# A change to a kernel

A Trainium2 kernel in raw Bass. Each change is traced through the code before it is run; then its result is given, and at the end why.

## The inputs

From the reference program:

~~~python
kernel_name = 'mk_vit_tower_d1_tok_img768_r4_6ebbcb'
~~~

The reference program's inputs, by name, type and shape:

~~~text
x: float32 [32, 3, 96, 96]
L0_tok_W: float32 [192, 768]
L0_tok_b: float32 [192]
L0_attn_w_norm1: float32 [192]
L0_attn_W_in: float32 [384, 192]
L0_attn_W_gate: float32 [384, 192]
L0_attn_W_xproj: float32 [128, 384]
L0_attn_W_dt: float32 [384, 96]
L0_attn_b_dt: float32 [384]
L0_attn_A_log: float32 [384, 16]
L0_attn_D_skip: float32 [384]
L0_attn_W_out: float32 [192, 384]
L0_attn_w_ffn_norm: float32 [192]
L0_attn_W_up: float32 [512, 192]
L0_attn_W_gate_ffn: float32 [512, 192]
L0_attn_W_down: float32 [192, 512]
L0_ffn_scale: float32 [192]
L0_ffn_gate_w: float32 [16, 192]
L0_ffn_gate_b: float32 [16]
L0_ffn_w1: float32 [16, 192, 384]
L0_ffn_b1: float32 [16, 384]
L0_ffn_w2: float32 [16, 192, 192]
L0_ffn_b2: float32 [16, 192]
~~~

## The kernel

This version passes the check below. Parts that the changes do not touch are left out, as marked.

~~~python
from contextlib import ExitStack
import numpy as np
import concourse.bass as bass
import concourse.mybir as mybir
F32 = mybir.dt.float32
F32R = mybir.dt.float32r
I32 = mybir.dt.int32
ALU = mybir.AluOpType
ACT = mybir.ActivationFunctionType
AX = mybir.AxisListType
P = 128
IMAGES, TOKENS_PER_IMAGE = 32, 36
CHUNK_IMAGES = 8
CHUNKS = IMAGES // CHUNK_IMAGES
T = CHUNK_IMAGES * TOKENS_PER_IMAGE
# ... lines 16 to 19 left out
NJ = INNER // P
NF = FFN_DIM // P
D8 = P // STATES
GROUPS_PER_BLOCK = P // D8
PAIRS = EXPERTS // 2
UNITS = 3 * PAIRS
PAIR_COLS = 6 * P
STEPS_PER_BLOCK = GROUPS_PER_BLOCK // 2
SCAN_STEPS = NJ * STEPS_PER_BLOCK
# ... lines 29 to 31 left out
MIX_ROWS = 32 + EXPERTS
# ... lines 33 to 39 left out
        self.sem, self.per_chunk, self.unit = semaphore, per_chunk, unit
    def at(self, chunk, k):
        return (chunk * self.per_chunk + k) * self.unit
def after_first(chunk):
    return not isinstance(chunk, int)
def schedule():
    pre = [("embed", 0), ("center", 0), ("variance", 0), ("scale", 0)]
    pre += [("inproj", j) for j in range(NJ)]
    pre += [("xproj", 0), ("delta", 0), ("broadcast", 0), ("log1p", 0), ("split", 0)]
    post = [("outproj", 0), ("variance2", 0), ("scale2", 0)] + [("ffn", k) for k in range(NF)]
    post += [("down", 0), ("center3", 0), ("variance3", 0), ("scale3", 0), ("topk", 0), ("weights", 0)]
    scan = []
    for i in range(SCAN_STEPS):
        j, r = divmod(i, STEPS_PER_BLOCK)
        if r == 2 and j + 1 < NJ:
# ... lines 55 to 64 stand in the diff
        pieces.append([("linear", u), ("mix", u)] + ([("down", u - 2)] if u % 2 and u > 2 else []))
    pieces.append([("scale", UNITS - 1)])
    pieces.append([("down", UNITS - 1), ("finish", 0)])
    out, half = [], 0
    for s in pre + scan + post:
        count = PIECES_BEFORE.get(s, 0)
        if s == ("scale3", 0):
            count = len(pieces)
        for _ in range(min(count, len(pieces))):
            out += [("B",) + p for p in pieces.pop(0)]
        if s in SPLIT_BEFORE:
            out.append(("prologue", "split_w1", half))
            half += 1
        out.append(("A",) + s)
    assert half == 2 * PAIRS
    return out
PIECES_BEFORE = {("center", 0): 2, ("variance", 0): 2, ("scale", 0): 3, ("inproj", 0): 2, ("inproj", 1): 1,
# ... lines 82 to 89 stand in the diff
              identity, out_main, out_rest):
    ORDER = schedule()
    UNITS_BEFORE_SCAN = sum(s[1] == "linear" for s in ORDER[:ORDER.index(("A", "scan", 0))])
    assert UNITS_BEFORE_SCAN == sum(s[1] == "gate" for s in ORDER[:ORDER.index(("A", "scan", 0))])
    with ExitStack() as ctx:
        def sb(name, shape, dt=F32):
            return ctx.enter_context(nc.sbuf_tensor(name, shape, dt))
# ... lines 97 to 110 left out
        w2 = sb("w2", [P, UNITS, HIDDEN])
        b2 = sb("b2", [EXPERTS, HIDDEN])
        vec = sb("vec", [P, vectors.shape[1]])
        decay = sb("decay", [P, NJ * GROUPS_PER_BLOCK])
        pick_unit = sb("pick_unit", [MIX_ROWS, UNITS, P], F32R)
        pick_group = sb("pick_group", [P, 2 * 4, P], F32R)
# ... lines 117 to 122 left out
        at, first = {}, 0
        for name, n in (("embed_b", 2), ("norm1", 2), ("norm2", 2), ("norm3", 2), ("dt_b", NJ),
                        ("skip", NJ), ("b1_gate", UNITS), ("b1_linear", UNITS)):
            at[name] = first
            first += n
        def col(name, k):
            return vec[:, at[name] + k:at[name] + k + 1]
# ... lines 130 to 142 left out
        b_all = sb("b_all", [P, T])
        c_all = sb("c_all", [P, T])
        sp_exp = sb("sp_exp", [P, NJ, T])
        dt = sb("dt", [P, NJ, T])
        u = sb("u", [P, NJ, T])
        y = sb("y", [P, NJ, T])
        ffn = sb("ffn", [P, NF, T])
# ... lines 150 to 156 stand in the diff
        t_in = sb("t_in", [P, 2, T])
        t_high = sb("t_high", [P, 2, T], F32R)
        t_low = sb("t_low", [P, 2, T], F32R)
        base = sb("base", [P, 2, T])
        logits = sb("logits", [RT, 3, EXPERTS + 4])
        replaced = sb("replaced", [RT, 3, EXPERTS + 4])
# ... lines 163 to 169 left out
        HALF = PAIR_COLS // 2
        w1 = sb("w1", [P, 2, 3, PAIR_COLS], F32R)
        scratch = sb("scratch", [P, 9 * T])
        w1_raw = scratch[:, 0:3 * 2 * HALF].rearrange("p (b a n) -> p b a n", b=3, a=2)
# ... lines 174 to 179 left out
        pa = ctx.enter_context(nc.psum_tensor("pa", [P, 3, 512], F32))
# ... lines 181 to 185 left out
        load_late = signal("load_late", 0)
        constants = signal("constants", 0)
        in_halved = signal("in_halved", 0)
        bias_raised = signal("bias_raised", 0)
        picks_rounded = signal("picks_rounded", 0)
        decay_exp = signal("decay_exp", 0)
        decay_ready = signal("decay_ready", 0)
        w1_raw_in = [signal(f"w1_raw_in{k}", 0) for k in range(3)]
# ... lines 194 to 216 left out
        bc_ready = signal("bc_ready", 2)
        pe_dt = signal("pe_dt", NJ)
        v_abs = signal("v_abs", NJ)
        v_max = signal("v_max", NJ)
# ... lines 221 to 223 left out
        dt_high = signal("dt_high", NJ)
        dt_low = signal("dt_low", NJ)
        u_high = signal("u_high", NJ)
        u_low = signal("u_low", 2 * NJ)
        pe_dt_all = signal("pe_dt_all", 2 * SCAN_STEPS)
        pe_u_all = signal("pe_u_all", SCAN_STEPS)
        decayed = signal("decayed", 2 * SCAN_STEPS)
        bx_ready = signal("bx_ready", SCAN_STEPS)
        scanned = signal("scanned", SCAN_STEPS)
        read_out = signal("read_out", SCAN_STEPS)
        pe_y = signal("pe_y", SCAN_STEPS)
# ... lines 235 to 254 left out
        pe_gate = signal("pe_gate", UNITS)
        pe_linear = signal("pe_linear", UNITS)
        pe_weight = signal("pe_weight", UNITS)
        gate_copied = signal("gate_copied", UNITS)
        linear_copied = signal("linear_copied", UNITS)
        gate_min = signal("gate_min", UNITS)
        linear_clip = signal("linear_clip", UNITS)
        g_tanh_ready = signal("g_tanh_ready", UNITS)
        gate_act = signal("gate_act", UNITS)
        glu_ready = signal("glu_ready", UNITS)
        hid_ready = signal("hid_ready", UNITS)
        pe_hid = signal("pe_hid", UNITS // 2)
# ... lines 267 to 269 left out
        def run(engine, steps):
            for phase, step, i in ORDER:
                if phase == "A" and step in steps:
                    steps[step](0, i)
                elif phase == "prologue" and step in steps:
                    steps[step](i)
            with engine.Fori(1, CHUNKS) as c:
                for phase, step, i in ORDER:
                    name = step if phase == "A" else "experts_" + step
                    if phase != "prologue" and name in steps:
                        steps[name](c if phase == "A" else c - 1, i)
            for phase, step, i in ORDER:
                if phase == "B" and "experts_" + step in steps:
                    steps["experts_" + step](CHUNKS - 1, i)
        raw_state = result[0:64, 0, 0:2 * P].rearrange("p (k n) -> p k n", k=2)
        raw_group = hid[:, :, :].rearrange("p a t -> p (a t)")[:, 0:8 * P].rearrange("p (q n) -> p q n", q=8)
        raw_unit = [tile[0:MIX_ROWS, :, :].rearrange("p a t -> p (a t)")[:, 0:8 * P].rearrange("p (n m) -> p n m", n=8)
                    for tile in (b_x, state, read)]
        def scan_slot(i, k):
            j, r = divmod(i, STEPS_PER_BLOCK)
            q, pair = divmod(r, 2)
            return j, q, 2 * pair + k
        def over_images(ap):
            return ap.rearrange("p (n l) -> p n l", n=CHUNK_IMAGES)[:, :, 1:TOKENS_PER_IMAGE]
        def twice(ap):
            return ap.unsqueeze(1).to_broadcast([P, 2, T])
        EMBED_LOADS = ((w_embed[:, :, :], embed_w), (vec[:, :], vectors), (mean_ones[:, :], ones_mean),
# ... lines 297 to 299 left out
                     (w_dt[:, :], dt_w), (decay[:, :], decay_log), (raw_group, group_pick),
                     (sum_channel[:, :, :], channel_sum))
        LATE_LOADS = ((w_out[:, :, :], out_w), (w_ffn[:, :, :], ffn_w), (w_ffn_rest[:, :, :], ffn_w_rest),
                      (w_down[:, :, :], ffn_down), (w_router[:, :], router_w),
                      (w_router_rest[:, :], router_w_rest), (b_router[:, :], router_b),
                      (w2[:, :, :], expert_w2), (b2[:, :], expert_b2),
# ... lines 306 to 320 stand in the diff
                        sp.dma_start(w1_store[e], w1[:, e % 2, :, :].bitcast(F32)).then_inc(w1_stored[e % 2].sem, 16)
                    for k in range(2):
                        sp.wait_ge(w1_stored[k].sem, 16 * PAIRS // 2)
                    for k in range(2):
                        sp.dma_start(w1[:, k, :, :].bitcast(F32), w1_store[k]).then_inc(w1_in[k].sem, 16)
            def embed(c, _):
                if after_first(c):
                    sp.wait_ge(pe_embed.sem, pe_embed.at(c - 1, 2))
                    sp.dma_start(x_patch[:, :, :], patches[c]).then_inc(patches_in.sem, 16)
            def experts_linear(c, un):
                e = un // 3
                if un % 3 == 2 and (e + 2 < PAIRS or after_first(c)):
                    sp.wait_ge(pe_linear.sem, pe_linear.at(c, un + 1))
                    sp.dma_start(w1[:, e % 2, :, :].bitcast(F32), w1_store[(e + 2) % PAIRS]).then_inc(w1_in[e % 2].sem, 16)
            def experts_finish(c, _):
                sp.wait_ge(result_part.sem, result_part.at(c, 1))
                sp.dma_start(out_main[c], result[:, 0, :]).then_inc(stored.sem, 16)
                sp.wait_ge(result_part.sem, result_part.at(c, 3))
                sp.dma_start(out_rest[c], result[0:REST, 1, :]).then_inc(stored.sem, 16)
            for dst, src in EMBED_LOADS[0:1]:
                sp.dma_start(dst, src).then_inc(load_embed.sem, 16)
            sp.dma_start(x_patch[:, :, :], patches[0]).then_inc(patches_in.sem, 16)
            for dst, src in EMBED_LOADS[1:]:
# ... lines 344 to 349 stand in the diff
                     "experts_linear": experts_linear, "experts_finish": experts_finish})
            sp.wait_ge(stored.sem, 2 * 16 * CHUNKS)
        @block.tensor
        def _(pe):
            def mm(out, lhsT, rhs, start, stop):
                return nc.tensor.matmul(out, lhsT, rhs, start=start, stop=stop)
            def embed(c, _):
                if not after_first(c):
                    pe.wait_ge(load_embed.sem, 16 * len(EMBED_LOADS))
                pe.wait_ge(patches_in.sem, patches_in.at(c, 1))
                if after_first(c):
                    pe.wait_ge(mix_copied.sem, mix_copied.at(c - 1, 1))
                    pe.wait_ge(root_steps.sem, root_steps.at(c - 1, 2 * ROOT_STEPS + 1))
                for m in range(2):
                    for k in range(KP):
                        last = mm(pa[:, m, 0:T], w_embed[:, k, m * P:(m + 1) * P], x_patch[:, k, :],
                                  k == 0, k == KP - 1)
                    last.then_inc(pe_embed.sem, 1)
            def feature_mean(bank, x, done):
                mm(pa[:, bank, 0:T], mean_ones[:, :], x[:, 0, :], True, False)
                mm(pa[:, bank, 0:T], mean_ones[0:REST, :], x[0:REST, 1, :], False, True).then_inc(done.sem, 1)
            def center(c, _):
                if after_first(c):
# ... lines 373 to 375 left out
            def token_means(bank):
                for i in range(3):
                    o = pa[0:RT, bank, i:i + 1]
                    mm(o, squares[:, 0, RT * i:RT * (i + 1)], mean_ones[:, 0:1], True, False)
                    last = mm(o, squares[0:REST, 1, RT * i:RT * (i + 1)], mean_ones[0:REST, 0:1], False, True)
                last.then_inc(pe_var.sem, 1)
            def spread_roots(c, n, banks):
                pe.wait_ge(root_steps.sem, root_steps.at(c, ROOT_STEPS * n))
                for k, bank in enumerate(banks):
                    last = mm(pa[:, bank, 0:T], ones[0:RT, :],
# ... lines 386 to 392 left out
            def two_tiles(bank, w, w_rest, which, m, done):
                mm(pa[:, bank, 0:T], w[:, which, m * P:(m + 1) * P], normed[:, 0, :], True, False)
                mm(pa[:, bank, 0:T], w_rest[:, which, m * P:(m + 1) * P], normed[0:REST, 1, :],
                   False, True).then_inc(done.sem, 1)
            def inproj(c, j):
                if j == 0:
                    if not after_first(c):
# ... lines 400 to 408 left out
            def xproj(c, _):
                pe.wait_ge(z_ready.sem, z_ready.at(c, NJ))
                for j in range(NJ):
                    last = mm(pa[:, 0, 0:T], w_xproj[:, j, :], z[:, j, :], j == 0, j == NJ - 1)
                last.then_inc(pe_xproj.sem, 1)
            def delta(c, _):
                pe.wait_ge(dt_in_ready.sem, dt_in_ready.at(c, 1))
                for j in range(NJ):
                    if j == 2:
                        pe.wait_ge(bc_copied.sem, bc_copied.at(c, 1))
                    mm(pa[:, (j + 1) % 3, 0:T], w_dt[:, j * P:(j + 1) * P], dt_in[:, :],
                       True, True).then_inc(pe_dt.sem, 1)
            def broadcast(c, _):
                if not after_first(c):
                    pe.wait_ge(picks_rounded.sem, 1)
                pe.wait_ge(bc_high.sem, bc_high.at(c, 1))
                pe.wait_ge(bc_low.sem, bc_low.at(c, 1))
                for k in range(2):
# ... lines 427 to 444 stand in the diff
                    pe.wait_ge(gate_copied.sem, gate_copied.at(c - 1, UNITS_BEFORE_SCAN))
                    pe.wait_ge(linear_copied.sem, linear_copied.at(c - 1, UNITS_BEFORE_SCAN))
                if i % STEPS_PER_BLOCK == 0:
# ... lines 448 to 456 stand in the diff
                elif i % STEPS_PER_BLOCK == 0:
                    pe.wait_ge(y_ready.sem, y_ready.at(c, i // STEPS_PER_BLOCK))
                pe.wait_ge(read_out.sem, read_out.at(c, i + 1))
                for k in range(2):
                    _, q, b = scan_slot(i, k)
                    last = mm(pa[32 * b:32 * b + 32, 2, 0:T], sum_channel[:, q, :],
                              read[:, i % 2, k * T:(k + 1) * T], q == 0, q == 3)
                last.then_inc(pe_y.sem, 1)
# ... lines 465 to 472 stand in the diff
                        last = mm(pa[:, m, 0:T], w_out[:, j, m * P:(m + 1) * P], y[:, j, :], j == 0, j == NJ - 1)
                last.then_inc(pe_out.sem, 1)
            def variance2(c, _):
                pe.wait_ge(squared.sem, squared.at(c, 2))
                token_means(2)
            def scale2(c, _):
# ... lines 479 to 491 left out
            def down(c, _):
                pe.wait_ge(ffn_ready.sem, ffn_ready.at(c, NF))
                for m in range(2):
                    for k in range(NF):
                        last = mm(pa[:, 1 + m, 0:T], w_down[:, k, m * P:(m + 1) * P], ffn[:, k, :],
                                  k == 0, k == NF - 1)
                last.then_inc(pe_down.sem, 1)
            def center3(c, _):
                pe.wait_ge(h1_ready.sem, h1_ready.at(c, 1))
                feature_mean(0, h0, pe_mean)
            def variance3(c, _):
                pe.wait_ge(squared.sem, squared.at(c, 3))
                token_means(1)
            def scale3(c, _):
                spread_roots(c, 3, (0, 2))
            def topk(c, _):
                pe.wait_ge(t_ready.sem, t_ready.at(c, 2))
                for i in range(3):
                    o = pa[0:RT, 2, EXPERTS * i:EXPERTS * (i + 1)]
                    mm(o, t_in[:, 0, RT * i:RT * (i + 1)], w_router[:, :], True, False)
                    mm(o, t_in[0:REST, 1, RT * i:RT * (i + 1)], w_router_rest[:, :], False, False)
# ... lines 513 to 518 stand in the diff
                                               ident[0:RT, 0:RT])
                last.then_inc(pe_mix.sem, 1)
            def experts_start(c, _):
                pe.wait_ge(mix_copied.sem, mix_copied.at(c, 1))
                pe.wait_ge(mix_high.sem, mix_high.at(c, 1))
                pe.wait_ge(mix_low.sem, mix_low.at(c, 1))
                pe.wait_ge(t_high_ready.sem, t_high_ready.at(c, 1))
                pe.wait_ge(t_low_ready.sem, t_low_ready.at(c, 1))
                mm(pb[:, SUM, 0:T], b2[:, 0:P], mix_w[:, :], True, False)
                mm(pb[0:REST, SUM_REST, 0:T], b2[:, P:HIDDEN], mix_w[:, :], True, False)
            def experts_up(bank, e, first):
# ... lines 530 to 532 left out
                mm(o, w[:, 0, :], t_high[:, 0, :], True, False)
                mm(o, w[:, 1, :], t_high[:, 0, :], False, False)
                mm(o, w[:, 0, :], t_low[:, 0, :], False, False)
                mm(o, w[:, 2, :], t_high[:, 1, :], False, False)
                return mm(o, w[0:REST, 2, :], t_low[0:REST, 1, :], False, True)
            def experts_gate(c, un):
                e, k = divmod(un, 3)
# ... lines 540 to 544 left out
            def experts_linear(c, un):
                e, k = divmod(un, 3)
# ... lines 547 to 549 left out
            def experts_scale(c, un):
                if un:
                    pe.wait_ge(hid_ready.sem, hid_ready.at(c, un))
                mm(pb[:, WEIGHT, 0:T], pick_unit[:, un, :], mix_parts[:, :], True, True).then_inc(pe_weight.sem, 1)
            def experts_down(c, v):
                pe.wait_ge(hid_ready.sem, hid_ready.at(c, v + 1))
                for un in (v - 1, v):
                    mm(pb[:, SUM, 0:T], w2[:, un, 0:P], hid[:, un % 4, :], False, un == UNITS - 1)
                for k, un in enumerate((v - 1, v)):
                    last = mm(pb[k * REST:(k + 1) * REST, SUM_REST, 0:T], w2[:, un, P:HIDDEN],
                              hid[:, un % 4, :], un == 1, un >= UNITS - 2)
                last.then_inc(pe_hid.sem, 1)
            run(pe, {
                "embed": embed, "center": center, "variance": variance, "scale": scale, "inproj": inproj,
                "xproj": xproj, "delta": delta, "broadcast": broadcast,
                "scan": expand,
                "collect": collect, "outproj": outproj, "variance2": variance2, "scale2": scale2,
                "ffn": ffn_up, "down": down, "center3": center3, "variance3": variance3, "scale3": scale3, "topk": topk,
# ... lines 568 to 571 left out
        def _(act):
            def activate(out, in_, func, **kw):
                return nc.scalar.activation(out, in_, func, **kw)
            def embed(c, _):
                if after_first(c):
                    act.wait_ge(base_ready.sem, base_ready.at(c - 1, 2))
                for m in range(2):
                    act.wait_ge(pe_embed.sem, pe_embed.at(c, m + 1))
                    activate(h0[:, m, :], pa[:, m, 0:T], ACT.Identity, bias=col("embed_b", m)).then_inc(embedded.sem, 1)
            def center(c, _):
                act.wait_ge(is_centered.sem, is_centered.at(c, 1))
                activate(squares[:, :, :], centered[:, :, :], ACT.Square).then_inc(squared.sem, 1)
            def inproj(c, j):
# ... lines 585 to 587 left out
                activate(gate_tanh[:, j % 2, :], pa[:, (2 * j + 1) % 3, 0:T], ACT.Tanh, scale=0.5)\
                    .then_inc(tanh_ready.sem, 1)
            def xproj(c, _):
                act.wait_ge(pe_xproj.sem, pe_xproj.at(c, 1))
                activate(dt_in[:, :], pa[0:DT_RANK, 0, 0:T], ACT.Copy).then_inc(dt_in_ready.sem, 1)
                act.wait_ge(bc_copied.sem, bc_copied.at(c, 1))
                activate(bc_parts[0:32, :], bc[:, :], ACT.Copy).then_inc(bc_high.sem, 1)
            def delta(c, _):
                for j in range(NJ):
                    act.wait_ge(pe_dt.sem, pe_dt.at(c, j + 1))
                    activate(sp_exp[:, j, :], pa[:, (j + 1) % 3, 0:T], ACT.Abs, bias=col("dt_b", j))\
                        .then_inc(v_abs.sem, 1)
                act.wait_ge(v_abs.sem, v_abs.at(c, NJ))
                activate(sp_exp[:, :, :], sp_exp[:, :, :], ACT.Exp, scale=-1.0).then_inc(exp_ready.sem, 1)
            def broadcast(c, _):
                for k, tile in enumerate((b_all, c_all)):
                    act.wait_ge(pe_bc.sem, pe_bc.at(c, k + 1))
                    activate(tile[:, :], pa[:, 1 + k, 0:T], ACT.Copy).then_inc(bc_ready.sem, 1)
            def split(c, j):
                act.wait_ge(poly.sem, poly.at(c, POLY_STEPS * (j + 1)))
                activate(dt_rows[0:P // 2, j, 0, :], dt[0:P // 2, j, :], ACT.Copy)
                activate(dt_rows[P // 2:P, j, 1, :], dt[P // 2:P, j, :], ACT.Copy).then_inc(dt_high.sem, 1)
# ... lines 610 to 615 stand in the diff
                    act.wait_ge(decay_ready.sem, 1)
                if i >= 2:
                    act.wait_ge(scanned.sem, scanned.at(c, i - 1))
                for k in range(2):
                    j, q, b = scan_slot(i, k)
                    group = GROUPS_PER_BLOCK * j + 4 * b + q
                    act.wait_ge(pe_dt_all.sem, pe_dt_all.at(c, 2 * i + k + 1))
                    activate(over_images(a_bar[:, i % 2, k * T:(k + 1) * T]), over_images(pa[:, k, 0:T]), ACT.Exp,
                             scale=decay[:, group:group + 1]).then_inc(decayed.sem, 1)
            def split_w1(n):
                e, half = divmod(n, 2)
                cols = slice(half * HALF, (half + 1) * HALF)
                act.wait_ge(w1_raw_in[n % 3].sem, 16 * (n // 3 + 1))
                if e >= 2:
                    act.wait_ge(w1_stored[e % 2].sem, 16 * (e // 2))
                activate(w1[:, e % 2, 0, cols], w1_raw[:, n % 3, 0, :], ACT.Copy)
                activate(w1[:, e % 2, 2, cols], w1_raw[:, n % 3, 1, :], ACT.Copy).then_inc(w1_high_done.sem, 1)
            def variance2(c, _):
                act.wait_ge(y1_ready.sem, y1_ready.at(c, 2))
                activate(squares[:, :, :], y1[:, :, :], ACT.Square).then_inc(squared.sem, 1)
            def ffn_gate_tanh(c, k):
# ... lines 637 to 639 left out
                activate(gate_tanh[:, k % 2, :], pa[:, (2 * k) % 3, 0:T], ACT.Tanh, scale=0.5).then_inc(ffn_tanh.sem, 1)
            def center3(c, _):
                act.wait_ge(is_centered.sem, is_centered.at(c, 2))
                activate(squares[:, :, :], centered[:, :, :], ACT.Square).then_inc(squared.sem, 1)
            def scale3(c, _):
                if after_first(c):
                    act.wait_ge(pe_linear.sem, pe_linear.at(c - 1, UNITS))
                act.wait_ge(t_ready.sem, t_ready.at(c, 2))
                activate(t_high[:, :, :], t_in[:, :, :], ACT.Copy).then_inc(t_high_ready.sem, 1)
            def topk(c, _):
                act.wait_ge(route_steps.sem, route_steps.at(c, 6))
                activate(route[:, :, :], route[:, :, :], ACT.Exp).then_inc(route_exp.sem, 1)
            def weights(c, _):
                act.wait_ge(pe_mix.sem, pe_mix.at(c, 1))
                activate(mix_w[:, :], pa[0:EXPERTS, 0, 0:T], ACT.Copy).then_inc(mix_copied.sem, 1)
                if after_first(c):
                    act.wait_ge(pe_weight.sem, pe_weight.at(c - 1, UNITS))
                act.wait_ge(mix_copied.sem, mix_copied.at(c, 1))
                activate(mix_parts[0:EXPERTS, :], mix_w[:, :], ACT.Copy).then_inc(mix_high.sem, 1)
            def experts_gate(c, un):
# ... lines 660 to 662 left out
                activate(g_raw, pb[:, GATE, 0:T], ACT.Identity, bias=col("b1_gate", un)).then_inc(gate_copied.sem, 1)
            def experts_linear(c, un):
# ... lines 665 to 667 left out
                activate(l_raw, pb[:, LINEAR, 0:T], ACT.Identity, bias=col("b1_linear", un))\
                    .then_inc(linear_copied.sem, 1)
            def experts_mix(c, un):
                act.wait_ge(gate_min.sem, gate_min.at(c, un + 1))
                if un:
                    act.wait_ge(gate_act.sem, gate_act.at(c, un))
                activate(g_tanh, g_min[un % 2], ACT.Tanh, scale=ALPHA / 2).then_inc(g_tanh_ready.sem, 1)
            act.wait_ge(load_ssm.sem, 16 * len(SSM_LOADS))
            activate(decay[:, :], decay[:, :], ACT.Exp).then_inc(decay_exp.sem, 1)
# ... lines 677 to 683 stand in the diff
                "experts_linear": experts_linear, "experts_mix": experts_mix})
        @block.vector
        def _(dve):
            def center(c, _):
                dve.wait_ge(embedded.sem, embedded.at(c, 2))
                dve.wait_ge(pe_mean.sem, pe_mean.at(c, 1))
                dve.tensor_tensor(centered[:, :, :], h0[:, :, :], twice(pa[:, 2, 0:T]), ALU.subtract)\
                    .then_inc(is_centered.sem, 1)
            def roots(c, n, bank, ln_eps, rms_eps):
# ... lines 693 to 696 left out
                dve.tensor_scalar(x[:, 0:3], v, ln_eps, None, ALU.add)
                dve.tensor_scalar(x[:, 3:6], v, 1.0 + rms_eps, ln_eps * rms_eps, ALU.mult, ALU.add)\
# ... lines 699 to 702 left out
                dve.tensor_scalar(r.bitcast(I32), bits, -1.0, ROOT_GUESS, ALU.mult, ALU.add)\
                    .then_inc(root_steps.sem, 1)
                for k in range(3):
                    dve.wait_ge(root_steps.sem, root_steps.at(c, step + 3 * k + 3))
                    dve.scalar_tensor_tensor(s, r, -0.5, r, ALU.mult, ALU.mult).then_inc(root_steps.sem, 1)
                    dve.wait_ge(root_steps.sem, root_steps.at(c, step + 3 * k + 4))
                    dve.tensor_tensor(s, s, x, ALU.mult).then_inc(root_steps.sem, 1)
                    dve.wait_ge(root_steps.sem, root_steps.at(c, step + 3 * k + 5))
                    dve.scalar_tensor_tensor(r, s, 1.5, r, ALU.add, ALU.mult).then_inc(root_steps.sem, 1)
                dve.wait_ge(root_steps.sem, root_steps.at(c, step + 12))
                dve.tensor_tensor(diag[:, :, :], ident[0:RT, 0:RT].unsqueeze(1).to_broadcast([RT, 6, RT]),
                                  r.unsqueeze(2).to_broadcast([RT, 6, RT]), ALU.mult).then_inc(root_steps.sem, 1)
            def variance(c, _):
                roots(c, 1, 2, 1e-5, 1e-6)
            def scale(c, _):
                dve.wait_ge(pe_root.sem, pe_root.at(c, 1))
                dve.tensor_tensor(y1[:, :, :], centered[:, :, :], twice(pa[:, 0, 0:T]), ALU.mult)\
                    .then_inc(y1_ready.sem, 1)
                for m in range(2):
                    dve.scalar_tensor_tensor(normed[:, m, :], centered[:, m, :], col("norm1", m),
                                             pa[:, 1, 0:T], ALU.mult, ALU.mult).then_inc(norm_ready.sem, 1)
            def inproj(c, j):
                dve.wait_ge(tanh_ready.sem, tanh_ready.at(c, j + 1))
                dve.scalar_tensor_tensor(z[:, j, :], gate_tanh[:, j % 2, :], 1.0, pa[:, (2 * j) % 3, 0:T],
                                         ALU.add, ALU.mult).then_inc(z_ready.sem, 1)
            def xproj(c, _):
# ... lines 729 to 734 left out
            def delta(c, _):
                for j in range(NJ):
                    dve.wait_ge(v_abs.sem, v_abs.at(c, j + 1))
                    dve.tensor_scalar(u[:, j, :], pa[:, (j + 1) % 3, 0:T], col("dt_b", j), 0.0,
                                      ALU.add, ALU.max).then_inc(v_max.sem, 1)
            def log1p(c, j):
                done = POLY_STEPS * j
                if j == 0:
                    dve.wait_ge(exp_ready.sem, exp_ready.at(c, 1))
                    dve.wait_ge(v_max.sem, v_max.at(c, NJ))
                dve.tensor_scalar(dt[:, j, :], sp_exp[:, j, :], LOG1P[-1], None, ALU.mult).then_inc(poly.sem, 1)
                for n, coefficient in enumerate(LOG1P[-2::-1]):
                    dve.wait_ge(poly.sem, poly.at(c, done + n + 1))
                    dve.scalar_tensor_tensor(dt[:, j, :], dt[:, j, :], coefficient, sp_exp[:, j, :],
                                             ALU.add, ALU.mult).then_inc(poly.sem, 1)
                dve.wait_ge(poly.sem, poly.at(c, done + POLY_STEPS - 1))
                dve.tensor_tensor(dt[:, j, :], dt[:, j, :], u[:, j, :], ALU.add).then_inc(poly.sem, 1)
            def split(c, j):
                dve.wait_ge(dt_high.sem, dt_high.at(c, j + 1))
                dve.tensor_tensor(dt_rows[P // 2:P, j, 0, :], dt[0:P // 2, j, :],
                                  dt_rows[0:P // 2, j, 0, :].bitcast(F32), ALU.subtract)
                dve.tensor_tensor(dt_rows[0:P // 2, j, 1, :], dt[P // 2:P, j, :],
                                  dt_rows[P // 2:P, j, 1, :].bitcast(F32), ALU.subtract).then_inc(dt_low.sem, 1)
# ... lines 758 to 772 stand in the diff
                if r == STEPS_PER_BLOCK - 1:
                    dve.wait_ge(pe_y.sem, pe_y.at(c, i + 1))
                    dve.scalar_tensor_tensor(y[:, j, :], z[:, j, :], col("skip", j), pa[:, 2, 0:T],
                                             ALU.mult, ALU.add).then_inc(y_ready.sem, 1)
            def outproj(c, _):
                dve.wait_ge(pe_out.sem, pe_out.at(c, 1))
                dve.tensor_tensor(y1[:, :, :], y1[:, :, :], pa[:, 0:2, 0:T], ALU.add).then_inc(y1_ready.sem, 1)
            def variance2(c, _):
                roots(c, 2, 2, 1e-6, 0.0)
            def scale2(c, _):
                dve.wait_ge(pe_root.sem, pe_root.at(c, 2))
                for m in range(2):
                    dve.scalar_tensor_tensor(normed[:, m, :], y1[:, m, :], col("norm2", m), pa[:, 0, 0:T],
                                             ALU.mult, ALU.mult).then_inc(norm_ready.sem, 1)
            def ffn_product(c, k):
# ... lines 788 to 790 left out
                dve.scalar_tensor_tensor(ffn_gate[:, :], gate_tanh[:, k % 2, :], 1.0, pa[:, (2 * k) % 3, 0:T],
                                         ALU.add, ALU.mult).then_inc(ffn_gated.sem, 1)
                dve.wait_ge(ffn_gated.sem, ffn_gated.at(c, k + 1))
                dve.wait_ge(pe_ffn.sem, pe_ffn.at(c, 2 * k + 2))
                dve.scalar_tensor_tensor(ffn[:, k, :], ffn_gate[:, :], 0.5, pa[:, (2 * k + 1) % 3, 0:T],
                                         ALU.mult, ALU.mult)\
                    .then_inc(ffn_ready.sem, 1)
            def down(c, _):
                dve.wait_ge(pe_down.sem, pe_down.at(c, 1))
                dve.tensor_tensor(y1[:, :, :], y1[:, :, :], pa[:, 1:3, 0:T], ALU.add).then_inc(y1_ready.sem, 1)
                dve.wait_ge(y1_ready.sem, y1_ready.at(c, 3))
                dve.tensor_tensor(h0[:, :, :], h0[:, :, :], y1[:, :, :], ALU.add).then_inc(h1_ready.sem, 1)
            def center3(c, _):
                dve.wait_ge(h1_ready.sem, h1_ready.at(c, 1))
                dve.wait_ge(pe_mean.sem, pe_mean.at(c, 2))
                dve.tensor_tensor(centered[:, :, :], h0[:, :, :], twice(pa[:, 0, 0:T]), ALU.subtract)\
                    .then_inc(is_centered.sem, 1)
            def variance3(c, _):
                roots(c, 3, 1, 1e-5, 1e-5)
            def scale3(c, _):
                dve.wait_ge(pe_root.sem, pe_root.at(c, 3))
                for m in range(2):
                    dve.scalar_tensor_tensor(t_in[:, m, :], centered[:, m, :], col("norm3", m),
                                             pa[:, 2, 0:T], ALU.mult, ALU.mult).then_inc(t_ready.sem, 1)
                dve.tensor_tensor(base[:, :, :], centered[:, :, :], twice(pa[:, 0, 0:T]), ALU.mult)\
# ... lines 816 to 820 left out
            def topk(c, _):
# ... lines 822 to 845 left out
                dve.tensor_tensor(route[:, :, :], route[:, :, :], chosen[:, :, :], ALU.mult)\
# ... lines 847 to 852 left out
                dve.tensor_tensor(route[:, :, :], route[:, :, :],
                                  route_sum[:, 1, :].unsqueeze(2).to_broadcast([RT, 3, E]), ALU.mult)\
                    .then_inc(route_steps.sem, 1)
                if after_first(c):
# ... lines 857 to 872 left out
            def experts_mix(c, un):
# ... lines 874 to 876 left out
                dve.scalar_tensor_tensor(g_act, g_tanh, 1.0, g_min[un % 2], ALU.add, ALU.mult)\
                    .then_inc(gate_act.sem, 1)
            def experts_scale(c, un):
# ... lines 880 to 883 left out
                dve.tensor_tensor(hid[:, un % 4, :], glu, pb[:, WEIGHT, 0:T], ALU.mult).then_inc(hid_ready.sem, 1)
            def experts_finish(c, _):
                dve.wait_ge(base_ready.sem, base_ready.at(c, 2))
                dve.wait_ge(pe_hid.sem, pe_hid.at(c, UNITS // 2))
                dve.tensor_tensor(result[:, 0, :], base[:, 0, :], pb[:, SUM, 0:T], ALU.add)\
                    .then_inc(result_part.sem, 1)
                dve.tensor_tensor(result[0:REST, 1, :], base[0:REST, 1, :], pb[0:REST, SUM_REST, 0:T], ALU.add)\
                    .then_inc(result_part.sem, 1)
                dve.wait_ge(result_part.sem, result_part.at(c, 2))
                dve.tensor_tensor(result[0:REST, 1, :], result[0:REST, 1, :], pb[REST:P, SUM_REST, 0:T], ALU.add)\
# ... lines 894 to 896 left out
            run(dve, {
                "center": center, "variance": variance, "scale": scale, "inproj": inproj, "xproj": xproj,
                "delta": delta, "log1p": log1p, "split": split, "scan": drive, "weights": weights,
                "advance": advance, "collect": collect, "outproj": outproj, "variance2": variance2,
                "scale2": scale2, "ffn": ffn_product, "down": down, "center3": center3,
                "variance3": variance3, "scale3": scale3, "topk": topk, "experts_gate": experts_gate,
                "experts_linear": experts_linear, "experts_mix": experts_mix,
                "experts_scale": experts_scale, "experts_finish": experts_finish})
        @block.gpsimd
        def _(pool):
            def split_w1(n):
                e, half = divmod(n, 2)
                cols = slice(half * HALF, (half + 1) * HALF)
                pool.wait_ge(w1_high_done.sem, n + 1)
                pool.tensor_tensor(w1[:, e % 2, 1, cols], w1_raw[:, n % 3, 0, :],
# ... lines 912 to 914 left out
                pool.tensor_tensor(low, w1_raw[REST:P, n % 3, 1, :], low.bitcast(F32), ALU.subtract)\
                    .then_inc(w1_low_done.sem, 1)
                pool.wait_ge(w1_low_done.sem, 2 * n + 2)
            def split(c, j):
                pool.wait_ge(poly.sem, poly.at(c, POLY_STEPS * (j + 1)))
                pool.tensor_tensor(u[:, j, :], dt[:, j, :], z[:, j, :], ALU.mult).then_inc(u_ready.sem, 1)
                pool.wait_ge(u_ready.sem, u_ready.at(c, j + 1))
                pool.wait_ge(u_high.sem, u_high.at(c, j + 1))
                pool.tensor_tensor(u_rows[P // 2:P, j, 0, :], u[0:P // 2, j, :],
                                   u_rows[0:P // 2, j, 0, :].bitcast(F32), ALU.subtract).then_inc(u_low.sem, 1)
                pool.wait_ge(u_low.sem, u_low.at(c, 2 * j + 1))
# ... lines 926 to 931 stand in the diff
                pool.wait_ge(scanned.sem, scanned.at(c, i + 1))
                if i >= 2:
                    pool.wait_ge(pe_y.sem, pe_y.at(c, i - 1))
                pool.tensor_tensor(read[:, i % 2, :].rearrange("p (k t) -> p k t", k=2),
                                   state[:, i % 2, :].rearrange("p (k t) -> p k t", k=2),
                                   twice(c_all[:, :]), ALU.mult).then_inc(read_out.sem, 1)
            def scale3(c, _):
                pool.wait_ge(base_ready.sem, base_ready.at(c, 1))
                pool.tensor_tensor(base[:, :, :], base[:, :, :], h0[:, :, :], ALU.add).then_inc(base_ready.sem, 1)
            def experts_mix(c, un):
# ... lines 942 to 945 left out
                pool.tensor_tensor(glu, g_act, l_clip[un % 2], ALU.mult).then_inc(glu_ready.sem, 1)
            pool.memset(ones[:, :], 1.0)
            pool.memset(a_bar[:, :, :], 0.0)
# ... lines 949 to 953 left out
            pool.tensor_scalar(w_in[:, 0, :], w_in[:, 0, :], 0.5, None, ALU.mult)
            pool.tensor_scalar(w_in_rest[:, 0, :], w_in_rest[:, 0, :], 0.5, None, ALU.mult)\
                .then_inc(in_halved.sem, 1)
            pool.wait_ge(decay_exp.sem, 1)
            pool.tensor_scalar(decay[:, :], decay[:, :], -1.0, None, ALU.mult).then_inc(decay_ready.sem, 1)
# ... lines 959 to 972 stand in the diff
    return w.reshape(n, P, -1).transpose(1, 0, 2)
def _picks():
    unit = np.zeros((MIX_ROWS, UNITS, P), np.float32)
    group = np.zeros((P, 2 * 4, P), np.float32)
    state = np.zeros((2 * 32, 2, P), np.float32)
    total = np.zeros((P, 4, 32), np.float32)
    col = np.arange(P)
    for part in range(2):
        for un in range(UNITS):
            pair, k = divmod(un, 3)
# ... lines 983 to 986 left out
        for k in range(2):
            state[32 * part + STATES * k + col % STATES, k, col] = 1
    for q in range(4):
        total[col, q, D8 * q + col // STATES] = 1
    return unit, group, state, total
def _layout(i):
# ... lines 993 to 1007 left out
    I = EXPERT_DIM
# ... lines 1009 to 1013 left out
    a["expert_w1"] = np.stack([w1[:, :P], np.concatenate([w1[:, P:], w1[:, P:]], axis=1)], axis=2)
    b1 = units(b1).reshape(UNITS, 2, P)
    w2 = w2.reshape(PAIRS, 2, I, HIDDEN)
    w2 = np.concatenate([w2[:, :, :P], w2[:, :, P:].reshape(PAIRS, 1, P, HIDDEN)], axis=1)
    a["expert_w2"] = w2.transpose(2, 0, 1, 3).reshape(P, UNITS, HIDDEN)
# ... lines 1019 to 1042 left out
~~~

## The check

Each version is built for the chip and then run in the instruction-level simulator with its race detector on. The run must end, and the outputs must be finite and agree with the reference within bounds. A version can fail by a data race, a semaphore race, a deadlock, NaN or inf, wrong values, a read of memory that it has not written, or a refusal by the build. The simulator fills memory that was never written with NaN and refuses most reads of bytes that still belong to an earlier tile.

## Change 1, to the kernel above

~~~diff
--- before.py
+++ after.py
@@ -55,10 +55,13 @@
             scan.append(("log1p", j + 1))
         if r == 4 and j + 1 < NJ:
             scan.append(("split", j + 1))
-        scan += [("scan", i), ("advance", i)]
-        if i >= 2:
-            scan.append(("collect", i - 2))
-    scan += [("collect", SCAN_STEPS - 2), ("collect", SCAN_STEPS - 1)]
+        scan.append(("scan", i))
+        if i >= 1:
+            scan.append(("advance", i - 1))
+        if i >= 3:
+            scan.append(("collect", i - 3))
+    scan += [("collect", SCAN_STEPS - 3), ("advance", SCAN_STEPS - 1), ("collect", SCAN_STEPS - 2),
+             ("collect", SCAN_STEPS - 1)]
     pieces = [[("start", 0)]]
     for u in range(UNITS):
         pieces.append([("gate", u)] + ([("scale", u - 1)] if u else []))
@@ -82,8 +85,9 @@
                  ("inproj", 2): 1, ("xproj", 0): 2, ("delta", 0): 2, ("broadcast", 0): 2, ("log1p", 0): 2,
                  ("split", 0): 6, ("scan", 0): 2, ("outproj", 0): 2, ("variance2", 0): 3, ("scale2", 0): 4,
                  ("ffn", 0): 2, ("ffn", 2): 1, ("down", 0): 2, ("center3", 0): 3, ("variance3", 0): 3}
-SPLIT_BEFORE = ([("xproj", 0), ("delta", 0), ("broadcast", 0), ("log1p", 0)] + [("scan", i) for i in range(1, 24, 3)]
-                + [("outproj", 0), ("scale2", 0), ("ffn", 0), ("down", 0)])
+SPLIT_BEFORE = [("inproj", 1), ("inproj", 2), ("xproj", 0), ("delta", 0), ("scan", 1), ("scan", 7), ("scan", 13),
+                ("scan", 19), ("outproj", 0), ("scale2", 0), ("ffn", 0), ("ffn", 2), ("down", 0), ("center3", 0),
+                ("variance3", 0), ("scale3", 0)]
 def vit_tower(nc, patches, embed_w, in_w, in_w_rest, xproj_w, dt_w, out_w, ffn_w, ffn_w_rest,
               ffn_down, router_w, router_w_rest, router_b, expert_w1, expert_w2, expert_b2,
               vectors, decay_log, unit_pick, group_pick, state_pick, channel_sum, ones_mean,
@@ -150,7 +154,7 @@
         dt_rows = sb("dt_rows", [P, NJ, 2, T], F32R)
         u_rows = sb("u_rows", [P, NJ, 2, T], F32R)
         a_bar = sb("a_bar", [P, 2, 2 * T])
-        b_x = sb("b_x", [P, 2, 2 * T])
+        b_x = sb("b_x", [P, 3, 2 * T])
         state = sb("state", [P, 2, 2 * T])
         read = sb("read", [P, 2, 2 * T])
         ffn_gate = sb("ffn_gate", [P, T])
@@ -306,15 +310,18 @@
                       *((raw_unit[k], unit_pick[:, 8 * k:8 * (k + 1), :]) for k in range(3)))
         @block.sync
         def _(sp):
+            def load_raw(n):
+                e, half = divmod(n, 2)
+                sp.dma_start(w1_raw[:, n % 3, :, :], expert_w1[e][:, :, half * HALF:(half + 1) * HALF])\
+                    .then_inc(w1_raw_in[n % 3].sem, 16)
             def split_w1(n):
                 if n >= 3:
                     sp.wait_ge(w1_low_done.sem, 2 * (n - 2))
                 if n >= 4 and n % 2 == 0:
                     e = n // 2 - 2
                     sp.dma_start(w1_store[e], w1[:, e % 2, :, :].bitcast(F32)).then_inc(w1_stored[e % 2].sem, 16)
-                e, half = divmod(n, 2)
-                sp.dma_start(w1_raw[:, n % 3, :, :], expert_w1[e][:, :, half * HALF:(half + 1) * HALF])\
-                    .then_inc(w1_raw_in[n % 3].sem, 16)
+                if n >= 3:
+                    load_raw(n)
                 if n == 2 * PAIRS - 1:
                     for e in (PAIRS - 2, PAIRS - 1):
                         sp.wait_ge(w1_low_done.sem, 2 * (2 * e + 2))
@@ -344,6 +351,8 @@
                 sp.dma_start(dst, src).then_inc(load_embed.sem, 16)
             for dst, src in SSM_LOADS:
                 sp.dma_start(dst, src).then_inc(load_ssm.sem, 16)
+            for n in range(3):
+                load_raw(n)
             for dst, src in LATE_LOADS:
                 sp.dma_start(dst, src).then_inc(load_late.sem, 16)
             run(sp, {"split_w1": split_w1, "embed": embed,
@@ -427,18 +436,7 @@
                     pe.wait_ge(v_max.sem, v_max.at(c, k + 1))
                     mm(pa[:, 1 + k, 0:T], pick_state[:, k, :], bc_parts[:, :], True, True).then_inc(pe_bc.sem, 1)
             def expand(c, i):
-                for k in range(2):
-                    j, q, b = scan_slot(i, k)
-                    if i == 0 and k == 0:
-                        pe.wait_ge(v_max.sem, v_max.at(c, NJ))
-                        pe.wait_ge(bc_ready.sem, bc_ready.at(c, 1))
-                    if i:
-                        pe.wait_ge(decayed.sem, decayed.at(c, 2 * i - 1 + k))
-                    if i % STEPS_PER_BLOCK == 0 and k == 0:
-                        pe.wait_ge(dt_high.sem, dt_high.at(c, j + 1))
-                        pe.wait_ge(dt_low.sem, dt_low.at(c, j + 1))
-                    mm(pa[:, k, 0:T], pick_group[:, 4 * (b % 2) + q, :], dt_rows[:, j, b // 2, :],
-                       True, True).then_inc(pe_dt_all.sem, 1)
+                j = i // STEPS_PER_BLOCK
                 if i:
                     pe.wait_ge(bx_ready.sem, bx_ready.at(c, i))
                 elif after_first(c):
@@ -448,9 +446,21 @@
                     pe.wait_ge(u_high.sem, u_high.at(c, j + 1))
                     pe.wait_ge(u_low.sem, u_low.at(c, 2 * j + 2))
                 for k in range(2):
-                    j, q, b = scan_slot(i, k)
+                    _, q, b = scan_slot(i, k)
                     last = mm(pb[:, k, 0:T], pick_group[:, 4 * (b % 2) + q, :], u_rows[:, j, b // 2, :], True, True)
                 last.then_inc(pe_u_all.sem, 1)
+                if i % STEPS_PER_BLOCK == 0:
+                    pe.wait_ge(dt_high.sem, dt_high.at(c, j + 1))
+                    pe.wait_ge(dt_low.sem, dt_low.at(c, j + 1))
+                for k in range(2):
+                    _, q, b = scan_slot(i, k)
+                    if i:
+                        pe.wait_ge(decayed.sem, decayed.at(c, 2 * i - 1 + k))
+                    elif k == 0:
+                        pe.wait_ge(v_max.sem, v_max.at(c, NJ))
+                        pe.wait_ge(bc_ready.sem, bc_ready.at(c, 1))
+                    mm(pa[:, k, 0:T], pick_group[:, 4 * (b % 2) + q, :], dt_rows[:, j, b // 2, :],
+                       True, True).then_inc(pe_dt_all.sem, 1)
             def collect(c, i):
                 if i == 0:
                     pe.wait_ge(bc_ready.sem, bc_ready.at(c, 2))
@@ -465,8 +475,6 @@
             def outproj(c, _):
                 if not after_first(c):
                     pe.wait_ge(load_late.sem, 16 * len(LATE_LOADS))
-                    pe.wait_ge(picks_rounded.sem, 2)
-                    pe.wait_ge(bias_raised.sem, 1)
                 pe.wait_ge(y_ready.sem, y_ready.at(c, NJ))
                 for m in range(2):
                     for j in range(NJ):
@@ -513,6 +521,9 @@
                     last = mm(o, ones[0:1, 0:RT], b_router[:, :], False, True)
                 last.then_inc(pe_logits.sem, 1)
             def weights(c, _):
+                if not after_first(c):
+                    pe.wait_ge(picks_rounded.sem, 2)
+                    pe.wait_ge(bias_raised.sem, 1)
                 pe.wait_ge(route_steps.sem, route_steps.at(c, 10))
                 for i in range(3):
                     last = nc.tensor.transpose(pa[0:EXPERTS, 0, RT * i:RT * (i + 1)], route[:, i, :],
@@ -610,6 +621,12 @@
                 act.wait_ge(u_ready.sem, u_ready.at(c, j + 1))
                 activate(u_rows[0:P // 2, j, 0, :], u[0:P // 2, j, :], ACT.Copy)
                 activate(u_rows[P // 2:P, j, 1, :], u[P // 2:P, j, :], ACT.Copy).then_inc(u_high.sem, 1)
+            def log1p(c, j):
+                if not after_first(c) and j == 0:
+                    act.wait_ge(load_late.sem, 16 * len(LATE_LOADS))
+                    for k in range(3):
+                        rounded = activate(pick_unit[:, 8 * k:8 * (k + 1), :], raw_unit[k], ACT.Copy)
+                    rounded.then_inc(picks_rounded.sem, 1)
             def decay_step(c, i):
                 if not after_first(c) and i == 0:
                     act.wait_ge(constants.sem, 1)
@@ -677,7 +694,7 @@
             act.wait_ge(load_embed.sem, 16 * len(EMBED_LOADS))
             run(act, {
                 "embed": embed, "center": center, "inproj": inproj, "xproj": xproj, "delta": delta,
-                "broadcast": broadcast, "split": split, "split_w1": split_w1,
+                "broadcast": broadcast, "log1p": log1p, "split": split, "split_w1": split_w1,
                 "scan": decay_step,
                 "variance2": variance2, "ffn": ffn_gate_tanh, "center3": center3, "scale3": scale3,
                 "topk": topk, "weights": weights, "experts_gate": experts_gate,
@@ -758,15 +775,17 @@
             def drive(c, i):
                 if i == 0:
                     dve.wait_ge(bc_ready.sem, bc_ready.at(c, 1))
+                if i >= 3:
+                    dve.wait_ge(scanned.sem, scanned.at(c, i - 2))
                 dve.wait_ge(pe_u_all.sem, pe_u_all.at(c, i + 1))
-                dve.tensor_tensor(b_x[:, i % 2, :].rearrange("p (k t) -> p k t", k=2), twice(b_all[:, :]),
+                dve.tensor_tensor(b_x[:, i % 3, :].rearrange("p (k t) -> p k t", k=2), twice(b_all[:, :]),
                                   pb[:, 0:2, 0:T], ALU.mult).then_inc(bx_ready.sem, 1)
             def advance(c, i):
                 dve.wait_ge(decayed.sem, decayed.at(c, 2 * i + 2))
                 dve.wait_ge(bx_ready.sem, bx_ready.at(c, i + 1))
                 if i >= 2:
                     dve.wait_ge(read_out.sem, read_out.at(c, i - 1))
-                dve.tensor_tensor_scan(state[:, i % 2, :], a_bar[:, i % 2, :], b_x[:, i % 2, :], 0.0,
+                dve.tensor_tensor_scan(state[:, i % 2, :], a_bar[:, i % 2, :], b_x[:, i % 3, :], 0.0,
                                        ALU.mult, ALU.add).then_inc(scanned.sem, 1)
             def collect(c, i):
                 j, r = divmod(i, STEPS_PER_BLOCK)
@@ -926,6 +945,11 @@
                 pool.tensor_tensor(u_rows[0:P // 2, j, 1, :], u[P // 2:P, j, :],
                                    u_rows[P // 2:P, j, 1, :].bitcast(F32), ALU.subtract).then_inc(u_low.sem, 1)
                 pool.wait_ge(u_low.sem, u_low.at(c, 2 * j + 2))
+            def outproj(c, _):
+                if not after_first(c):
+                    pool.wait_ge(load_late.sem, 16 * len(LATE_LOADS))
+                    linear = vec[:, at["b1_linear"]:at["b1_linear"] + UNITS]
+                    pool.tensor_scalar(linear, linear, 1.0, None, ALU.add).then_inc(bias_raised.sem, 1)
             def advance(c, i):
                 if i == 0:
                     pool.wait_ge(bc_ready.sem, bc_ready.at(c, 2))
@@ -959,14 +983,8 @@
             pool.tensor_scalar(pick_state[:, :, :], raw_state, 1.0, None, ALU.mult)
             pool.tensor_scalar(pick_group[:, :, :], raw_group, 1.0, None, ALU.mult)\
                 .then_inc(picks_rounded.sem, 1)
-            pool.wait_ge(load_late.sem, 16 * len(LATE_LOADS))
-            for k in range(3):
-                rounded = pool.tensor_scalar(pick_unit[:, 8 * k:8 * (k + 1), :], raw_unit[k], 1.0, None, ALU.mult)
-            rounded.then_inc(picks_rounded.sem, 1)
-            linear = vec[:, at["b1_linear"]:at["b1_linear"] + UNITS]
-            pool.tensor_scalar(linear, linear, 1.0, None, ALU.add).then_inc(bias_raised.sem, 1)
-            run(pool, {"split_w1": split_w1, "split": split, "advance": advance, "scale3": scale3,
-                       "experts_mix": experts_mix})
+            run(pool, {"split_w1": split_w1, "split": split, "advance": advance, "outproj": outproj,
+                       "scale3": scale3, "experts_mix": experts_mix})
 def _twice(w):
     return np.concatenate([w, w[..., P:HIDDEN]], axis=-1)
 def _tiles(w, n):
~~~

### Trace

1. Hunks in the diff's order.
 - `schedule`: "advance" trails "scan" by one step and "collect" by three, with a new tail.
 - `SPLIT_BEFORE`: new positions for the `split_w1` halves.
 - `b_x`: [P, 2, 2T] becomes [P, 3, 2T].
 - sync: `load_raw` factored out, and loads 0 to 2 issued before LATE_LOADS.
 - PE `expand`: the u matmuls (pb) now come before the dt matmuls (pa).
 - PE `outproj` to `weights`: the waits `picks_rounded` 2 and `bias_raised` 1 move later.
 - ACT: new `log1p` rounding `pick_unit` from `raw_unit`, incrementing `picks_rounded`, and its entry in `run`.
 - DVE: `drive` and `advance` use slot i % 3, with a new wait on `scanned`.
 - Pool: new `outproj` raising the `b1_linear` columns; the preamble loses its `load_late` wait, rounding and raise.

2. Schedule counts. `range(1, 24, 3)` gives 8 entries beside 4 + 4 in the old list, so 2 * PAIRS = 16. UNITS is 24 from the three groups of 8, so PAIRS = 8. The new list has 4 (inproj 1, 2, xproj, delta), 4 (scan 1, 7, 13, 19), 4 (outproj, scale2, ffn 0, ffn 2) and 4 (down, center3, variance3, scale3), which is 16. Every name occurs once, so `assert half == 2 * PAIRS` holds.
 With D8 = 8 there are 16 groups, STEPS_PER_BLOCK = 8, NJ = 3 and SCAN_STEPS = 24. At i = 23 the loop emits advance 22 and collect 20. The tail emits collect 21, advance 23, collect 22 and collect 23. Each step appears exactly once. B pieces sit only before scan 0 and after the scan, as before.

3. Does the new order deadlock? PE runs expand 0, 1, 2, 3, collect 0, expand 4, collect 1. DVE runs drive 0, drive 1, advance 0, drive 2, advance 1, drive 3, advance 2.
 - i = 1: expand needs `bx_ready` 1 (drive 0), then `decayed` 1 and 2 (decay 0). Drive 1 needs `pe_u_all` 2, which is incremented before the dt waits.
 - i = 3: expand needs `bx_ready` 3 (drive 2, behind advance 0) and `decayed` 6. Decay 2 waits `scanned` 1, which is advance 0. Drive 3 waits `scanned` 1, already issued on DVE. Advance 2 needs `read_out` 1, and pool advance 0 needs only `scanned` 1 and `bc_ready` 2.
 - i = 12: expand needs drive 11 and decay 11; decay 11 needs `scanned` 10, advance 9, which precedes drive 11. Advance 9 needs `read_out` 8, pool advance 7, needing `pe_y` 6, which is collect 5 and comes after expand 8. Collect 9 after expand 12 needs `read_out` 10; pool advance 9 needs `pe_y` 8, collect 7.
 - Tail: collect 21 needs `read_out` 22; advance 23 needs `read_out` 22 and `decayed` 48; pool advance 23 needs `pe_y` 22, collect 21. It drains.

4. Block crossings inside the scan. Split 1 sits before scan 4. Pool reaches it after advance 2, which needs `scanned` 3 and `pe_y` 1; both come from work up to expand 3 and collect 0. ACT split 1 waits `poly` from DVE log1p 1 (before drive 2) and `u_ready` from pool. DVE split waits `dt_high`. No link points forward. PE collect 8 waits `y_ready` 1, given by DVE collect 7 after advance 9, and PE has issued expand 11 by then. Closed.

5. Is b_x overwritten early? Drive i writes slot i % 3, last read by advance i - 3, which is scan count i - 2: `dve.wait_ge(scanned.sem, scanned.at(c, i - 2))`. For i = 3 that is count 1, and for i = 23 it is count 21, advance 20, slot 2. Advance i reads slot i % 3 after `bx_ready` i + 1. For the next chunk, DVE collect 23 waited `pe_y` 24, which follows `read_out` 24 and `scanned` 24. Closed.

6. The other scan buffers. a_bar: decay i waits `scanned` i - 1, so advance i - 2 has finished. state: advance i waits `read_out` i - 1. read: pool waits `pe_y` i - 1. Each is the two-slot count.
 pb banks 0 and 1: expand waits `bx_ready` i, the previous reader. pa bank k: the count 2i - 1 + k is exactly decay i - 1, half k. At i = 0 the `v_max` NJ and `bc_ready` 1 waits still precede the first dt matmul; the earlier u matmuls touch only pb, and their `u_high`, `u_low` and expert-copy waits precede them. After the scan, PE has passed `read_out` 24, which follows `bx_ready` 24, before any later expert write to pb. No bank conflict.

7. `raw_unit` lies in b_x, state and read, and is now read by ACT just before split 0 rather than by the pool preamble. May drive 0 overwrite it first? Drive 0 waits `pe_u_all` 1, whose matmuls follow `pe.wait_ge(u_high.sem, u_high.at(c, j + 1))`. `u_high` is incremented by ACT's split, after log1p in ACT's queue; the Trainium skill gives ScalarE's queue as strict FIFO in its page "PSUM — Partial Sum Buffer", though that alone speaks of issue. The same increments already stand for the earlier un-incremented ACT copy in split.
 On completion, more is available: between them ACT's split waits `poly` and `u_ready`, which do not cover the rounding, so the cover is ACT finishing its instructions in order. The increment of `rounded` itself relies on that order for three writes. Read by the kernel's own conventions it closes.
 The view remains valid: three slots of 576 give 1728 columns, and 1024 are taken. ACT Copy from SBUF F32 into F32R on partitions from 0 matches its other uses.

8. `picks_rounded` now has two incrementing engines. Can ACT's increment meet PE's wait for 1? ACT's `broadcast` precedes its `log1p` and waits `pe_bc.at(c, k + 1)`; those matmuls follow `pe.wait_ge(picks_rounded.sem, 1)`. The ACT increment is therefore ordered after that wait, and pool's increment before it. The wait for 2 needs both. No semaphore race.

9. First readers of the late data. `pick_unit` is first read by PE `experts_scale`, in phase B and after prologue `weights`, which waits 2. `b1_linear` is read by ACT `experts_linear`; ACT `weights` waits `pe_mix`, after PE's `bias_raised` wait. Pool's outproj write touches only the `b1_linear` columns of vec, and other engines read other columns meanwhile. Both new steps are guarded by `not after_first(c)`, so the loop emits neither.

10. w1 path. Loads 0 to 2 fill three distinct slots of scratch at the start, with no earlier writer printed. For n = 3, sync waits `w1_low_done` 2, meaning half 0 is fully split, before reusing slot 0; that also orders its `w1_raw_in` increment after ACT's wait for 16. For n = 4 it waits 4 and stores e = 0, both halves ready. ACT half 4 waits `w1_stored` 16. At n = 15 the tail waits and reloads are unchanged, so expert writes into scratch follow `w1_in`, hence the last split read. The aliases in lines 174 to 179 are left out.

11. Space. b_x grows by 2304 bytes per partition. Many allocations are left out, so no total can be formed.

12. No fault stands. The riskiest new access is drive 0's write over the `raw_unit` bytes in b_x, closed by the `u_high` wait in `expand`; next is the shared `picks_rounded`, closed by ACT's `pe_bc` wait. The remaining doubts are the unseen SBUF total and scratch aliases. The forecast is that the version passes.

Verdict before the run: it passes the check (chance of passing: 88 in 100).

### Result

The version passed the check.

## Why change 1 passed

A near version failed with a data race:

~~~text
RaceCondition: Single-core race (core 0)
WRITE(b_x) without proper synchronization with prior op READ(b_x) which is DVE instruction #53, but this WRITE is only synchronized with DVE instructions through #52.
Prior Instruction I-3324 : DVE TensorScalarPtr wait:S[bx_ready]>=2 out=[dt.float32@state_set+576:[[1152, 128], [1, 576]]] in=[dt.float32@a_bar_set+576:[[1152, 128], [1, 576]], 0, dt.float32@b_x_set+576:[[1152, 128], [1, 576]]] op0=AluOpType.mult reverse0=False op1=AluOpType.add reverse1=False apply_transpose=False is_tensor_scalar_addr=False is_scalar_tensor_tensor=True is_tensor_tensor_scan=True negate_second_output=False  update:S[scanned]++1
[cut]
~~~

From that version to this one (the hunks that bear on the fault; 3 others are left out):

~~~diff
--- before.py
+++ after.py
@@ -155,5 +155,5 @@
         u_rows = sb("u_rows", [P, NJ, 2, T], F32R)
         a_bar = sb("a_bar", [P, 2, 2 * T])
-        b_x = sb("b_x", [P, 2, 2 * T])
+        b_x = sb("b_x", [P, 3, 2 * T])
         state = sb("state", [P, 2, 2 * T])
         read = sb("read", [P, 2, 2 * T])
@@ -770,6 +776,8 @@
                 if i == 0:
                     dve.wait_ge(bc_ready.sem, bc_ready.at(c, 1))
+                if i >= 3:
+                    dve.wait_ge(scanned.sem, scanned.at(c, i - 2))
                 dve.wait_ge(pe_u_all.sem, pe_u_all.at(c, i + 1))
-                dve.tensor_tensor(b_x[:, i % 2, :].rearrange("p (k t) -> p k t", k=2), twice(b_all[:, :]),
+                dve.tensor_tensor(b_x[:, i % 3, :].rearrange("p (k t) -> p k t", k=2), twice(b_all[:, :]),
                                   pb[:, 0:2, 0:T], ALU.mult).then_inc(bx_ready.sem, 1)
             def advance(c, i):
@@ -778,5 +786,5 @@
                 if i >= 2:
                     dve.wait_ge(read_out.sem, read_out.at(c, i - 1))
-                dve.tensor_tensor_scan(state[:, i % 2, :], a_bar[:, i % 2, :], b_x[:, i % 2, :], 0.0,
+                dve.tensor_tensor_scan(state[:, i % 2, :], a_bar[:, i % 2, :], b_x[:, i % 3, :], 0.0,
                                        ALU.mult, ALU.add).then_inc(scanned.sem, 1)
             def collect(c, i):
~~~

The riskiest place is `b_x`. With "advance" one step behind "scan", DVE issues drive i before advance i - 1, so while drive i writes, scans i - 1 and i - 2 may be unfinished. What keeps it right is slot `i % 3` with `dve.wait_ge(scanned.sem, scanned.at(c, i - 2))`: the last reader of that slot is advance i - 3, whose increment makes the count i - 2. The slot and the wait came in together, so the run does not tell whether the third slot alone would have passed: the `pe_u_all` wait already follows drive i - 1, which DVE issues after advance i - 3.

The near version has two slots and no such wait. There drive i reuses the slot of advance i - 2, issued just before it on DVE. Its message names a scan reading `b_x_set+576`, slot 1, after `bx_ready` >= 2, which is advance 1; the unsynchronized write is then drive 3 (likely; the message names only the reader). Knowledge reached DVE #52 while the reader is #53, so DVE program order is not accepted as the ordering. The rule comes from the message; the Trainium skill's VectorE page says that the pipeline drain does not make a same-engine read-after-write safe, while the case here is a write after a read.

`raw_unit` rounding in ACT `log1p` is ordered before drive 0 through ACT's later `u_high` increment, PE's `u_high` wait and `pe_u_all`.

On a chip. No chip run of this version is shown, and a pass in the simulator leaves that open.

The trace in hindsight. The forecast was right. Step 5 decided it: count i - 2, 21 at i = 23, and slot 2 all recount correctly.

Steps 7 and 12 speak only of drive 0, and for it the `u_high` wait does close the access, but drive 0 writes only b_x slot 0. The bytes in slot 1 (columns 576 to 1023) are drive 1's, and state and read belong to advance steps, all behind drive 0's chain.

Step 7 rested partly on a guess about in-order completion on ACT, "Read by the kernel's own conventions it closes"; the pass settles that for the checker only. Step 10 left the scratch aliases unseen and step 11 the space total; the build and run settle both for this version.

To carry over. When a consumer is moved one step behind its producer on the same engine, recount the slots and require a wait that follows the last reader of the reused slot (its own count, or a chain from the increment of a later compute instruction of that engine), or an explicit drain; DVE issue order did not satisfy the race detector here.
